# A change to a kernel

A Trainium2 kernel in raw Bass. Each change is traced through the code before it is run; then its result is given, and at the end why.

## The inputs

From the reference program:

~~~python
kernel_name = 'mk_decoder_postln_d1_seqx_r4_c3e902'
~~~

The reference program's inputs, by name, type and shape:

~~~text
x: float32 [8, 256, 512]
ctx_2048: float32 [8, 256, 512]
L0_attn_slope_rate: float32 [16, 1, 1]
L0_attn_Wqkv: float32 [6144, 512]
L0_attn_Wg: float32 [2048, 512]
L0_attn_norm_w: float32 [2048]
L0_attn_Wo: float32 [512, 2048]
L0_xattn_time_decay: float32 [512]
L0_xattn_time_first: float32 [512]
L0_ffn_w_fc: float32 [2048, 512]
L0_ffn_w_proj: float32 [512, 2048]
~~~

## The kernel

This version passes the check below. Parts that the changes do not touch are left out, as marked.

~~~python
from contextlib import ExitStack
import concourse.bass as bass
from concourse import mybir
P = 128
F32 = mybir.dt.float32
F32R = mybir.dt.float32r
F16 = mybir.dt.float16
ALU = mybir.AluOpType
ACT = mybir.ActivationFunctionType
AX_X = mybir.AxisListType.X
BATCH, SEQ, HID = 8, 256, 512
TOKENS = BATCH * SEQ
HEADS, DH = 16, 128
INNER = 2048
KT = HID // P
FT = INNER // P
GT = 512
GROUPS = TOKENS // GT
TILES = TOKENS // P
BT = SEQ // P
PROJ = 4
UNITS = HEADS * GROUPS
CHUNKS = 16
CW = KT * INNER * 2 // CHUNKS
LN_EPS = 1e-5
FFN_EPS = 1e-6
RMS_EPS = 1.1920928955078125e-07
X_SCALE = 64.0
# ... lines 29 to 35 stand in the diff
            return ctx.enter_context(nc.semaphore(name))
        def sb(name, shape, dt=F32, stack=ctx):
            return stack.enter_context(nc.sbuf_tensor(name, shape, dt))
        bank = [ctx.enter_context(nc.psum_tensor(f"bank{i}", [P, 512], F32)) for i in range(8)]
        resid = sb("resid", [P, TILES, HID])
        tern = sb("tern", [P, CHUNKS, CW], F16)
        ident = sb("ident", [P, P])
        ones = sb("ones", [P, P])
        neg_half = sb("neg_half", [P, TILES])
        neg_slope = sb("neg_slope", [P, HEADS])
# ... lines 46 to 50 left out
        ew = sb("ew", [P, KT])
        u_neg = sb("u_neg", [P, KT])
        u_min = sb("u_min", [P, KT])
# ... lines 54 to 96 left out
        p_lo = sb("p_lo", [P, 2, SEQ], F32R, att)
# ... lines 98 to 102 left out
        dist_i = o_sq[:, 0:SEQ].bitcast(mybir.dt.int32)
        att.close()
        ffn = ExitStack()
        x_in = sb("x_in", [P, BT, HID], F32, ffn)
# ... lines 107 to 128 stand in the diff
        sc_pr = sb("sc_pr", [P, BT], F32, ffn)
        hsum = sb("hsum", [P, BT, 4], F32, ffn)
        hsum_dump = sb("hsum_dump", [P, 4], F32, ffn)
        nmean = sb("nmean", [P, BT], F32, ffn)
        hssq = sb("hssq", [P, BT], F32, ffn)
        ffn.close()
# ... lines 135 to 140 left out
        wo_scaled, wo_hi_ok, wo_split = sem("wo_scaled"), sem("wo_hi_ok"), sem("wo_split")
# ... lines 142 to 144 left out
        projected, evacuated = sem("projected"), sem("evacuated")
        scored, masked_off, masked = sem("scored"), sem("masked_off"), sem("masked")
        v_turned, v_ready = sem("v_turned"), sem("v_ready")
# ... lines 148 to 156 left out
        dec_exp, ew_ok, states0 = sem("dec_exp"), sem("ew_ok"), sem("states0")
        bias_ok, aa0_ok = sem("bias_ok"), sem("aa0_ok")
# ... lines 159 to 161 left out
        x1_ok, x1_turned, key_ok = sem("x1_ok"), sem("x1_turned"), sem("key_ok")
        ek1_ok, ek2_ok, bv_ok, ev_ok = sem("ek1_ok"), sem("ek2_ok"), sem("bv_ok"), sem("ev_ok")
        den_ok, num_ok = sem("den_ok"), sem("num_ok")
        inv_ok, y_ok = sem("inv_ok"), sem("y_ok")
        scans_ok, r_ok, r_turned, x2_ok = sem("scans_ok"), sem("r_ok"), sem("r_turned"), sem("x2_ok")
# ... lines 167 to 171 left out
        col_done, col_ok = sem("col_done"), sem("col_ok")
        pr_done, pr_read, scfc_ok, out_ok, stored = sem("pr_done"), sem("pr_read"), sem("scfc_ok"), sem("out_ok"), sem("stored")
        PJ = bank[0:2]
        SC = bank[2:4]
        OT, VT = bank[4], bank[5]
        YB = bank[6:8]
        Q, K, V, G = range(PROJ)
        TR = bank[0:2]
        FC = bank[2:4]
        HT = bank[4:6]
        PR = bank[6:8]
# ... lines 183 to 185 left out
        def wait(eng, s, value):
            if not isinstance(value, int) or value > 0:
                eng.wait_ge(s, value)
# ... lines 189 to 266 left out
        def _(pe):
            mm = nc.tensor.matmul
            def project(h, g, j, fresh=False):
# ... lines 270 to 273 left out
                for kt in range(KT):
# ... lines 275 to 280 left out
                    last = mm(PJ[j % 2][:, :], b, c, start=False, stop=kt == KT - 1)
# ... lines 282 to 293 left out
            def mix(u):
                pe.wait_ge(v_ready, u + 1)
                pe.wait_ge(v_split, u + 1)
                wait(pe, squared, u)
                for b in range(2):
                    pe.wait_ge(masked, 2 * u + b + 1)
# ... lines 300 to 305 left out
                    last = mm(OT[:, o + P:o + SEQ], v_r[:, 2 * b + 1, :], probs[:, b, SEQ:SEQ + P],
                              start=False, stop=True)
                last.then_inc(mixed, 1)
            def turn_v(u):
                pe.wait_ge(evacuated, PROJ * u + V + 1)
                wait(pe, v_ready, u)
                for t in range(KT):
                    last = nc.tensor.transpose(VT[:, t * P:(t + 1) * P], v_t[:, t * P:(t + 1) * P], ident[:, :])
                last.then_inc(v_turned, 1)
            def output(h, u, tt):
                if tt == 0:
                    pe.wait_ge(u_ok, u + 1)
                    pe.wait_ge(wo_split, h + 1)
                wait(pe, y_added, 4 * u + tt - 1)
                c = slice(tt * P, (tt + 1) * P)
                mm(YB[tt % 2][:, :], u_hi[:, c], wo_hi[:, :], start=True, stop=False)
                mm(YB[tt % 2][:, :], u_hi[:, c], wo_lo[:, :], start=False, stop=False)
                mm(YB[tt % 2][:, :], u_lo[:, c], wo_hi[:, :], start=False, stop=True).then_inc(y_done, 1)
            def square_totals(g0, g1):
                for t in range(KT * g0, KT * g1):
# ... lines 326 to 332 stand in the diff
                    scores(u - 1, 0)
# ... lines 334 to 346 stand in the diff
                project(h, g, V)
                if lag1:
                    mix(u - 1)
                project(h, g, G)
                if final:
                    pe.wait_ge(rms_in_ok, 1)
                turn_v(u)
            pe.wait_ge(ident_ok, 1)
            for g in range(GROUPS):
                unit(0, g, g >= 1, g >= 2, fresh=True)
            with pe.Fori(1, ABS_HEADS + 1) as h:
                for g in range(GROUPS):
                    unit(h, g)
            pe.wait_ge(abs_two_ok, 1)
            pe.wait_ge(masked, 2 * (GROUPS * (ABS_HEADS + 1) - 1))
            mm(SC[0][:, 0:2], ones[:, :], abs_two[:, :], start=True, stop=True).then_inc(gamma_ok, 1)
            pe.wait_ge(thr_ok, 6)
            with pe.Fori(ABS_HEADS + 1, HEADS - 1) as h:
# ... lines 365 to 380 stand in the diff
                for t in range(BT):
                    for ct in range(KT):
                        last = nc.tensor.transpose(TR[t][:, ct * P:(ct + 1) * P], num[:, ct, t * P:(t + 1) * P],
                                                   ident[:, :])
                last.then_inc(r_turned, 1)
            def turn_x2(b, s):
                for t in range(BT):
                    pe.wait_ge(x2_ok, BT * b + t + 1)
                    wait(pe, gelu_ok, 4 * BT * b - 1 + t)
                    for kt in range(KT):
                        last = nc.tensor.transpose(FC[t][:, kt * P:(kt + 1) * P],
                                                   x2[:, s, t, kt * P:(kt + 1) * P], ident[:, :])
                    last.then_inc(xq_turned, 1)
            def fc(b, t, f):
# ... lines 395 to 400 left out
                wait(pe, gelu_ok, 4 * n + f - 1)
                for kt in range(KT):
# ... lines 403 to 405 left out
                    last = mm(FC[f % 2][:, :], xq_lo[:, t, kt, :], w, start=False, stop=kt == KT - 1)
                last.then_inc(fc_done, 1)
            def turn_h(b, t, j):
                m = 4 * (BT * b + t) + j
                pe.wait_ge(gelu_ok, m + 1)
                wait(pe, hql_ok, m - 1)
                for i in range(4):
                    k = 4 * j + i
                    last = nc.tensor.transpose(HT[j % 2][:, i * P:(i + 1) * P], hid[:, t, k * P:(k + 1) * P],
                                               ident[:, :])
                last.then_inc(hq_turned, 1)
            def proj(b, t, j0=0, j1=4):
                n = BT * b + t
                if j0 == 0:
                    wait(pe, pr_read, n - 1)
                for j in range(j0, j1):
                    pe.wait_ge(hqh_ok, 4 * n + j + 1)
                    pe.wait_ge(hql_ok, 4 * n + j + 1)
                    for k in range(4 * j, 4 * j + 4):
# ... lines 425 to 427 left out
                        last = mm(PR[t][:, :], hq_lo[:, t, k, :], w, start=False, stop=k == FT - 1)
                if j1 == 4:
                    last.then_inc(pr_done, 1)
            def row(b, s, next_row=True, second_row=True):
# ... lines 432 to 437 left out
                if next_row:
                    turn_back(b + 1)
                turn_h(b, 1, 0)
                turn_h(b, 1, 1)
                proj(b, 0, 2, 4)
                turn_h(b, 1, 2)
                turn_h(b, 1, 3)
# ... lines 445 to 451 stand in the diff
                pe.wait_ge(masked, 2 * UNITS)
                for k in range(FT):
                    c = KT * INNER + k * HID
                    last = mm(FC[1][:, :], ones16[:, :], tern[:, c // CW, c % CW:c % CW + HID],
# ... lines 456 to 478 stand in the diff
            pe.wait_ge(y_added, 4 * U)
            row(0, 0)
            with pe.Fori(0, (BATCH - 4) // 2) as i:
                row(2 * i + 1, 1)
# ... lines 483 to 487 left out
        def _(act):
            fn = nc.scalar.activation
            def decay(h):
                wait(act, masked, 2 * GROUPS * (h - 1))
                fn(decays[:, bass.ds(h & 1, 1), :], dist[:, :], ACT.Exp,
                   scale=neg_slope[:, bass.ds(h, 1)]).then_inc(decay_exp, 1)
            def split_x(g, kt):
                act.wait_ge(xraw_in[kt] if g == 0 else xraw_in[KT + g - 1], 16)
                fn(x_hi[:, g, kt, :], resid[:, 4 * g + kt, :], ACT.Copy).then_inc(x_hi_ok, 1)
            def evacuate(u, j):
                act.wait_ge(projected, PROJ * u + j + 1)
                if j in (Q, K):
                    wait(act, scored, 2 * u)
                    dst = (q_t, k_t)[j][:, :]
                elif j == V:
                    wait(act, v_turned, u)
                    dst = v_t[:, :]
                else:
                    wait(act, gate_done, u)
                    dst = g_t[:, :]
                src = PJ[j % 2][:, :]
                if j == G:
                    fn(dst, src, ACT.Tanh, scale=0.5).then_inc(evacuated, 1)
                else:
                    fn(dst, src, ACT.Silu).then_inc(evacuated, 1)
            def square(u):
                act.wait_ge(gate_done, u + 1)
                wait(act, sq_added, u)
                fn(o_sq[:, :], OT[:, :], ACT.Square).then_inc(squared, 1)
            def split_q(u):
                act.wait_ge(evacuated, PROJ * u + Q + 1)
                fn(q_hi[:, :], q_t[:, :], ACT.Copy).then_inc(q_hi_ok, 1)
            def split_k(u):
                act.wait_ge(evacuated, PROJ * u + K + 1)
                fn(k_hi[:, :, :], first_keys(k_t), ACT.Copy).then_inc(k_hi_ok, 1)
            def split_probs(u):
                for b in range(2):
                    act.wait_ge(masked_off, 2 * u + b + 1)
                    fn(p_hi[:, b, :], probs[:, b, 0:SEQ], ACT.Copy).then_inc(p_hi_ok, 1)
            def copy_v(u):
                act.wait_ge(v_turned, u + 1)
# ... lines 529 to 538 stand in the diff
                            split_probs(u - 1)
                    if j == K:
                        split_k(u)
                    if j == K and split:
                        for kt in range(KT):
                            split_x(split, kt)
                if lag1:
                    square(u - 1)
                evacuate(u, G)
                copy_v(u)
# ... lines 549 to 553 left out
            for g in range(GROUPS):
                unit(0, g, g >= 1, split=g + 1 if g < GROUPS - 1 else None)
                if g == 1:
                    decay(1)
                    act.wait_ge(small_in, 16 * 3)
                    fn(exp_dec[:, :], dec[:, :], ACT.Exp).then_inc(dec_exp, 1)
                    act.wait_ge(dec_exp, 1)
                    fn(ew[:, :], exp_dec[:, :], ACT.Exp, scale=-1.0).then_inc(ew_ok, 1)
            with act.Fori(1, HEADS - 1) as h:
                for g in range(GROUPS):
                    unit(h, g)
# ... lines 565 to 584 stand in the diff
                    fn(xq_hi[:, t, :, :], FC[t][:, :].rearrange("p (a b) -> p a b", a=KT), ACT.Copy,
                       scale=X_SCALE).then_inc(xqh_ok, 1)
            def gelu(b, t, f):
                n = BT * b + t
                if f == 0:
                    wait(act, hq_turned, 4 * (n - 1))
                act.wait_ge(fc_done, 4 * n + f + 1)
                fn(hid[:, t, f * 512:(f + 1) * 512], FC[f % 2][:, :], ACT.Gelu, scale=sc_fc[:, t:t + 1],
                   accum_out=hsum[:, t, f:f + 1]).then_inc(gelu_ok, 1)
            def mean(b, t):
                n = BT * b + t
                act.wait_ge(gelu_ok, 4 * n + 4)
                wait(act, pr_read, n - 1)
# ... lines 598 to 604 left out
            def result_norm(b):
                act.wait_ge(shift_ok[NO], b + 1)
                for t in range(BT):
                    fn(y_out[:, t, :], y_out[:, t, :], ACT.Identity, scale=rstd[:, NO, t:t + 1],
                       bias=nshift[:, NO, t:t + 1]).then_inc(out_ok, 1)
            def second_norm(b):
                act.wait_ge(shift_ok[NR], b + 1)
                for t in range(BT):
                    fn(x2[:, bass.ds(b & 1, 1), t, :], TR[t][:, :], ACT.Identity, scale=rstd_r[:, 0, t:t + 1],
                       bias=nshift[:, NR, t:t + 1]).then_inc(x2_ok, 1)
            def input_norm(b):
                act.wait_ge(shift_ok[NX], b)
                for t in range(BT):
                    fn(x1[:, t, :], x1[:, t, :], ACT.Identity, scale=rstd[:, NX, t:t + 1],
                       bias=nshift[:, NX, t:t + 1]).then_inc(x1_ok, 1)
            def split_h(b, t, j):
                n = BT * b + t
                if j == 0:
                    wait(act, pr_done, n - 1)
# ... lines 624 to 626 left out
            def row(b, first=False, next_row=True, second_row=True):
# ... lines 628 to 644 left out
                if second_row:
                    input_norm(b + 2)
                split_h(b, 1, 2)
                split_h(b, 1, 3)
# ... lines 649 to 665 stand in the diff
                row(b)
            row(BATCH - 2, second_row=False)
            row(BATCH - 1, next_row=False, second_row=False)
            result_norm(BATCH - 1)
        @block.vector
        def _(dve):
            v = nc.vector
            stt, tt, ts = v.scalar_tensor_tensor, v.tensor_tensor, v.tensor_scalar
            def split_w(h, j):
# ... lines 675 to 678 left out
                wait(dve, projected, PROJ * (GROUPS * h - 1) + j + 1)
# ... lines 680 to 684 left out
            def split_wo(h):
                dve.wait_ge(woraw_in, 16 * h + 16)
                wait(dve, y_done, 4 * GROUPS * h)
                ts(raw[:, 0, :], raw[:, 0, :], normw[:, bass.ds(h, 1)], 0.5, ALU.mult, ALU.mult).then_inc(wo_scaled, 1)
# ... lines 689 to 691 left out
                tt(wo_lo[:, :], raw[:, 0, :], wo_hi[:, :].bitcast(F32), ALU.subtract).then_inc(wo_split, 1)
            def mask(h, u, b):
                dve.wait_ge(scored, 2 * u + b + 1)
                wait(dve, mixed, u)
                hh = bass.ds(h & 1, 1)
                tt(probs[:, b, 0:SEQ], SC[b][:, 0:SEQ], decays[:, hh, :], ALU.mult).then_inc(masked_off, 1)
                tt(probs[:, b, SEQ:SEQ + P], SC[b][:, SEQ:SEQ + P], decays[:, hh, 0:P], ALU.mult).then_inc(masked, 1)
            def split_q(u):
                dve.wait_ge(q_hi_ok, u + 1)
                wait(dve, scored, 2 * u)
                tt(q_lo[:, :], q_t[:, :], q_hi[:, :].bitcast(F32), ALU.subtract).then_inc(q_split, 1)
            def split_k(u):
                dve.wait_ge(k_hi_ok, u + 1)
                tt(k_lo[:, :, :], first_keys(k_t), k_hi[:, :, :].bitcast(F32), ALU.subtract).then_inc(k_split, 1)
            def split_v(u):
                dve.wait_ge(v_ready, u + 1)
# ... lines 708 to 714 left out
            def add_y(u, g, t):
                dve.wait_ge(y_done, 4 * u + t + 1)
                if t == 0:
                    wait(dve, y_added, 4 * u)
                tt(resid[:, 4 * g + t, :], resid[:, 4 * g + t, :], YB[t % 2][:, :], ALU.add).then_inc(y_added, 1)
            def gate(u):
                dve.wait_ge(mixed, u + 1)
                dve.wait_ge(evacuated, PROJ * u + G + 1)
                stt(gated[:, :], g_t[:, :], 1.0, OT[:, :], ALU.add, ALU.mult).then_inc(gate_done, 1)
                wait(dve, y_done, 4 * u)
                dve.wait_ge(gate_done, u + 1)
                v.tensor_copy(u_hi[:, :], gated[:, :]).then_inc(u_hi_ok, 1)
                dve.wait_ge(u_hi_ok, u + 1)
                tt(u_lo[:, :], gated[:, :], u_hi[:, :].bitcast(F32), ALU.subtract).then_inc(u_ok, 1)
            def split_x(g, kt):
# ... lines 730 to 736 stand in the diff
                    dve.wait_ge(decays_ok, h + 1)
                if lag1:
                    mask(h1, u - 1, 0)
                    mask(h1, u - 1, 1)
                    split_v(u - 1)
                if g == 0 and lag1:
                    split_w(h, G)
                if lag2:
                    add_y(u - 2, (g - 2) % GROUPS, 0)
                    add_y(u - 2, (g - 2) % GROUPS, 1)
                if lag1:
                    split_probs(u - 1)
                split_q(u)
                if lag2:
                    add_y(u - 2, (g - 2) % GROUPS, 2)
                    add_y(u - 2, (g - 2) % GROUPS, 3)
                split_k(u)
                if split:
                    for kt in range(KT):
                        split_x(split, kt)
                if final:
                    mean_squares(0, 1)
# ... lines 759 to 764 stand in the diff
            ts(neg_slope[:, :], slope_in[:, :], -1.0, None, ALU.mult).then_inc(dve_const, 1)
            split_w(0, Q)
            for kt in range(KT):
                split_x(0, kt)
            for j in (K, V, G):
# ... lines 770 to 772 left out
            for g in range(GROUPS):
                if g >= 2:
                    dve.wait_ge(x_zeroed, g - 1)
                unit(0, g, g >= 1, g >= 2, split=g + 1 if g < GROUPS - 1 else None)
            for j in (Q, K, V):
                split_w(1, j)
            dve.wait_ge(x_zeroed, GROUPS)
# ... lines 780 to 786 stand in the diff
                    if g == GROUPS - 1 and not last:
                        for j in (Q, K, V):
                            split_w(h + 1, j)
            with dve.Fori(1, ABS_HEADS + 1) as h:
                def magnitude(g):
                    c = 4 * h - 4 + g
                    dve.wait_ge(fraw_in, 16 * c + 16)
                    v.tensor_reduce(abs_sum[:, bass.ds(c, 1)], w_raw[:, :], axis=AX_X, op=ALU.add,
# ... lines 795 to 797 left out
            v.tensor_reduce(abs_two[:, :], abs_sum[:, :].rearrange("p (a b) -> p a b", a=2), axis=AX_X,
                            op=ALU.add).then_inc(abs_two_ok, 1)
            dve.wait_ge(gamma_ok, 1)
            half_n = 0.5 / (HID * INNER)
            for k in range(2):
# ... lines 803 to 805 left out
                ts(cols, src, sign * half_n, sign * 0.5 * FFN_EPS, ALU.mult, ALU.add).then_inc(thr_ok, 1)
            n_w = HID * INNER
            ts(w_fc_scale[:, :], SC[0][:, 0:1], -1.0 / (n_w * X_SCALE), None, ALU.mult).then_inc(thr_ok, 1)
            ts(h_inv[:, :], SC[0][:, 0:1], 1.0 / (n_w * H_SCALE), FFN_EPS / H_SCALE, ALU.mult,
               ALU.add).then_inc(thr_ok, 1)
            dve.wait_ge(thr_ok, 4)
            v.reciprocal(h_scale[:, :], h_inv[:, :]).then_inc(thr_ok, 1)
            ts(w_pr_scale[:, :], SC[0][:, 1:2], -1.0 / n_w, h_inv[:, 0:1], ALU.mult, ALU.mult).then_inc(thr_ok, 1)
# ... lines 814 to 832 left out
            def link(ins):
                ins.then_inc(dstep, 1)
                dve.wait_ge(dstep, steps.next())
# ... lines 836 to 844 left out
            def variances(k, eps):
# ... lines 846 to 848 left out
                ts(var_e[:, k, 1:2], mv[:, k, 1, 1:2], eps, None, ALU.add).then_inc(var_ok[k], 1)
            def shift(k, b):
                dve.wait_ge(rstd_ok[k], b + 1)
                stt(nshift[:, k, :], mv[:, k, :, 0], -1.0, rstd[:, k, :], ALU.mult, ALU.mult).then_inc(shift_ok[k], 1)
            def input_sum(b):
                dve.wait_ge(xin_in, 16 * b + 16)
                wait(dve, x1_turned, b)
                for t in range(BT):
                    i = bass.ds(BT * b + t, 1)
                    last = step(stt(x1[:, t, :], resid[:, i, :], rms[:, i], x_in[:, t, :], ALU.mult, ALU.add))
                after(last)
                after(bn(NX, 0, x1[:, 0, :]))
                bn(NX, 1, x1[:, 1, :])
                variances(NX, LN_EPS)
            def first_input_norm():
                dve.wait_ge(rstd_ok[NX], 1)
                for t in range(BT):
# ... lines 866 to 872 stand in the diff
                for c in range(KT):
                    bb_state(b, c)
# ... lines 875 to 885 stand in the diff
                for t in range(BT):
                    dve.wait_ge(xqh_ok, BT * b + t + 1)
                    stt(xq_lo[:, t, :, :], FC[t][:, :].rearrange("p (a b) -> p a b", a=KT), X_SCALE, xq_hi[:, t, :, :],
                        ALU.mult, ALU.subtract).then_inc(xql_ok, 1)
            def split_h(b, t, j):
                dve.wait_ge(hqh_ok, 4 * (BT * b + t) + j + 1)
                stt(hq_lo[:, t, 4 * j:4 * j + 4, :], HT[j % 2][:, :].rearrange("p (a b) -> p a b", a=4),
                    h_scale[:, 0:1], hq_hi[:, t, 4 * j:4 * j + 4, :], ALU.mult, ALU.subtract).then_inc(hql_ok, 1)
            def second_stats(b):
                dve.wait_ge(r_turned, b + 1)
                after(bn(NR, 0, TR[0][:, :]))
                bn(NR, 1, TR[1][:, :])
                for t in range(BT):
                    aggregate(NR, t)
                    step(ts(var_r[:, 0, t:t + 1], mv[:, NR, t, 1:2], LN_EPS, None, ALU.add))
                    last = ts(var_r[:, 1, t:t + 1], mv[:, NR, t, 1:2], 1.0 + FFN_EPS, FFN_EPS * LN_EPS, ALU.mult,
                              ALU.add)
                    if t == 0:
                        step(last)
                last.then_inc(var_ok[NR], 1)
            def second_shift(b):
                dve.wait_ge(rstd_ok[NR], b + 1)
                stt(nshift[:, NR, :], mv[:, NR, :, 0], -1.0, rstd_r[:, 0, :], ALU.mult,
                    ALU.mult).then_inc(shift_ok[NR], 1)
                return step(tt(sc_x[:, :], var_r[:, 0, :], rstd_r[:, 0, :], ALU.mult))
            def fc_scale(b, root):
                after(root)
                link(tt(sc_x[:, :], sc_x[:, :], rstd_r[:, 1, :], ALU.mult))
                wait(dve, gelu_ok, 4 * BT * b)
                ts(sc_fc[:, :], sc_x[:, :], w_fc_scale[:, 0:1], None, ALU.mult).then_inc(scfc_ok, 1)
            def result(b, t, s):
# ... lines 917 to 919 left out
                if t == 0:
                    wait(dve, stored, 16 * b)
# ... lines 922 to 925 left out
            def row(b, s, first=False, next_row=True, second_row=True):
# ... lines 927 to 950 left out
                if next_row:
                    root = second_shift(b + 1)
# ... lines 953 to 958 left out
                ts(var_e[:, NH, :], hssq[:, :], 1.0 / INNER, FFN_EPS, ALU.mult, ALU.add).then_inc(var_ok[NH], 1)
                split_h(b, 1, 2)
                split_h(b, 1, 3)
                if next_row:
                    split_x2(b + 1)
                dve.wait_ge(rstd_ok[NH], b + 1)
                link(ts(sc_pr[:, :], rstd[:, NH, :], w_pr_scale[:, 0:1], None, ALU.mult))
                after(result(b, 0, s))
                bn(NO, 0, y_out[:, 0, :])
            def mean_squares(g0, g1):
                n = 1 if g0 == 0 else 2
# ... lines 970 to 985 stand in the diff
            ts(u_neg[:, :], fst[:, :], -1.0, 0.0, ALU.mult, ALU.min).then_inc(bias_ok, 1)
            ts(u_min[:, :], fst[:, :], 0.0, None, ALU.min).then_inc(bias_ok, 1)
            dve.wait_ge(ew_ok, 1)
            head(HEADS - 1, lambda g: None)
            U = UNITS
            mask(HEADS - 1, U - 1, 0)
# ... lines 992 to 1016 stand in the diff
            row(0, 0, first=True)
            s1 = steps.n
            row_steps = 24
# ... lines 1020 to 1034 left out
        def _(pool):
            g_ = nc.gpsimd
            g_.memset(ident[:, :], 0.0).then_inc(pool_const, 1)
            g_.memset(ones[:, :], 1.0).then_inc(pool_const, 1)
            g_.memset(ones16[:, :], 1.0).then_inc(pool_const, 1)
            g_.memset(neg_half[:, :], -0.5).then_inc(pool_const, 1)
            g_.memset(sq_sum[:, :, :], 0.0).then_inc(pool_const, 1)
            g_.iota(dist_i, [[1, SEQ]], 0, -1).then_inc(dist_ok, 1)
            pool.wait_ge(dist_ok, 1)
            g_.tensor_scalar(dist[:, :], dist_i, 0.0, None, ALU.max).then_inc(dist_ok, 1)
# ... lines 1045 to 1050 left out
            def cut_decay(h):
                pool.wait_ge(decay_exp, h + 1)
                d = decays[:, bass.ds(h & 1, 1), 0:P]
                g_.tensor_tensor(d, d, tri[:, :], ALU.mult).then_inc(decays_ok, 1)
            def clear(g):
                pool.wait_ge(x_lo_ok, KT * (g + 1))
                g_.memset(resid[:, 4 * g:4 * g + 4, :], 0.0).then_inc(x_zeroed, 1)
            def add_squares(u, g):
                pool.wait_ge(squared, u + 1)
                wait(pool, sq_added, u - GROUPS + 1)
                g_.tensor_tensor(sq_sum[:, g, :], sq_sum[:, g, :], o_sq[:, :], ALU.add).then_inc(sq_added, 1)
            cut_decay(0)
            for g in range(GROUPS):
                clear(g)
                if g >= 1:
                    add_squares(g - 1, g - 1)
                if g == 1:
                    cut_decay(1)
            add_squares(GROUPS - 1, GROUPS - 1)
            with pool.Fori(1, HEADS - 1) as h:
                for g in range(GROUPS):
# ... lines 1072 to 1079 stand in the diff
                g_.tensor_tensor(rms[:, c], rms_in[:, c], neg_half[:, c], ALU.pow).then_inc(rms_ok, 1)
            rms_root(0, 1)
            def root(k, b):
                pool.wait_ge(var_ok[k], b + 1)
                g_.tensor_tensor(rstd[:, k, :], var_e[:, k, :], neg_half[:, 0:BT], ALU.pow).then_inc(rstd_ok[k], 1)
            def second_root(b):
                pool.wait_ge(var_ok[NR], b + 1)
                g_.tensor_tensor(rstd_r[:, :, :], var_r[:, :, :], neg_half[:, 0:2 * BT].rearrange("p (a b) -> p a b", a=2),
                                 ALU.pow).then_inc(rstd_ok[NR], 1)
            def weighted(b):
                pool.wait_ge(ctx_in, 16 * b + 16)
                pool.wait_ge(ek1_ok, KT * b + KT)
                wait(pool, scans_ok, 2 * KT * b)
                g_.tensor_tensor(t1[:, :, :], ek1[:, :, :], val[:, :, :], ALU.mult).then_inc(bv_ok, 1)
                g_.tensor_copy(aa[:, :, 0:1], val[:, :, 0:1]).then_inc(aa0_ok, 1)
                pool.wait_ge(ek2_ok, KT * b + KT)
                g_.tensor_tensor(t2[:, :, :], ek2[:, :, :], val[:, :, :], ALU.mult).then_inc(ev_ok, 1)
            def numerator(b):
                wait(pool, r_turned, b)
                pool.wait_ge(scans_ok, 2 * KT * (b + 1))
                pool.wait_ge(aa0_ok, b + 1)
                pool.wait_ge(ev_ok, b + 1)
# ... lines 1102 to 1114 stand in the diff
                    weighted(b + 1)
                    denominator(b + 1)
                    numerator(b + 1)
                if not first:
                    root(NO, b - 1)
                if next_row:
                    fraction(b + 1, 0)
                    fraction(b + 1, 1)
                if second_row:
                    root(NX, b + 2)
                if next_row:
# ... lines 1126 to 1140 stand in the diff
            row(BATCH - 2, second_row=False)
            row(BATCH - 1, next_row=False, second_row=False)
            root(NO, BATCH - 1)
def kernel(x, ctx_2048, L0_attn_slope_rate, L0_attn_Wqkv, L0_attn_Wg, L0_attn_norm_w, L0_attn_Wo,
# ... lines 1145 to 1175 left out
~~~

## The check

Each version is built for the chip and then run in the instruction-level simulator with its race detector on. The run must end, and the outputs must be finite and agree with the reference within bounds. A version can fail by a data race, a semaphore race, a deadlock, NaN or inf, wrong values, a read of memory that it has not written, or a refusal by the build. The simulator fills memory that was never written with NaN and refuses most reads of bytes that still belong to an earlier tile. The race detector takes semaphore waits and drains, with what follows from them, as order. Queue order serves between TensorE's matmuls and transposes, except in the row-tile case below; on another engine it does not order a compute instruction's write after an earlier compute instruction's read, whatever the distance. It also counts as data races, when nothing orders them, two engines on one PSUM bank and 32-partition quadrant, reads included; two matmuls from different row tiles of one tiling mode into one bank and quadrant; and two Pool instructions in which different Q7 cores both read or both write the same 16 partitions, the cores being counted from each operand's start partition. A wait on an engine's compute instruction covers its earlier compute instructions. Most reads of SBUF or PSUM bytes last written under another tensor's name are refused, padding included.

## Change 1, to the kernel above

~~~diff
--- before.py
+++ after.py
@@ -29,7 +29,6 @@
 H_SCALE = 8.0
 ABS_HEADS = 4
 TERN_HEADS = 8
-SQ = SEQ + 1
 def decoder_layer(nc, x_t, x_rows, ctx_t, w_heads, slopes, norm_w, decay, first, w_ffn, out):
     with ExitStack() as ctx:
         def sem(name):
@@ -107,22 +106,22 @@
         x1 = sb("x1", [P, BT, HID], F32, ffn)
         val = sb("val", [P, KT, SEQ], F32, ffn)
         key = sb("key", [P, KT, SEQ], F32, ffn)
-        aa = sb("aa", [P, KT, SQ], F32, ffn)
-        bb = sb("bb", [P, KT, SQ], F32, ffn)
+        x2 = sb("x2", [P, 2, BT, HID], F32, ffn)
+        y_out = sb("y_out", [P, BT, HID], F32, ffn)
+        xq_hi = sb("xq_hi", [P, BT, KT, P], F16, ffn)
+        xq_lo = sb("xq_lo", [P, BT, KT, P], F16, ffn)
         ek1 = sb("ek1", [P, KT, SEQ], F32, ffn)
         ek2 = sb("ek2", [P, KT, SEQ], F32, ffn)
+        num = sb("num", [P, KT, SEQ], F32, ffn)
+        den = sb("den", [P, KT, SEQ], F32, ffn)
+        aa = sb("aa", [P, KT, SEQ], F32, ffn)
+        bb = sb("bb", [P, KT, SEQ], F32, ffn)
+        hid_sq = sb("hid_sq", [P, INNER], F32, ffn)
         t1 = sb("t1", [P, KT, SEQ], F32, ffn)
         t2 = sb("t2", [P, KT, SEQ], F32, ffn)
-        num = sb("num", [P, KT, SEQ], F32, ffn)
-        den = sb("den", [P, KT, SEQ], F32, ffn)
-        x2 = sb("x2", [P, 2, BT, HID], F32, ffn)
-        xq_hi = sb("xq_hi", [P, BT, KT, P], F16, ffn)
-        xq_lo = sb("xq_lo", [P, BT, KT, P], F16, ffn)
         hid = sb("hid", [P, BT, INNER], F32, ffn)
-        hid_sq = sb("hid_sq", [P, INNER], F32, ffn)
         hq_hi = sb("hq_hi", [P, BT, FT, P], F16, ffn)
         hq_lo = sb("hq_lo", [P, BT, FT, P], F16, ffn)
-        y_out = sb("y_out", [P, BT, HID], F32, ffn)
         col_sum = sb("col_sum", [P, HID], F32, ffn)
         sc_x = sb("sc_x", [P, BT], F32, ffn)
         sc_fc = sb("sc_fc", [P, BT], F32, ffn)
@@ -326,7 +325,16 @@
                     last = mm(VT[:, t:t + 1], sq_sum[:, t // 4, (t % 4) * P:(t % 4 + 1) * P], ones[:, 0:1],
                               start=True, stop=True)
                 last.then_inc(sq_total, 1)
-            def unit(h, g, lag1=True, lag2=True, fresh=False, final=False):
+            def turn_x1(b, to):
+                pe.wait_ge(x1_ok, BT * b + BT)
+                wait(pe, x2_ok, BT * b)
+                for ct in range(KT):
+                    for t in range(BT):
+                        o = (ct % 2) * SEQ + t * P
+                        last = nc.tensor.transpose(to[ct // 2][:, o:o + P], x1[:, t, ct * P:(ct + 1) * P],
+                                                   ident[:, :])
+                last.then_inc(x1_turned, 1)
+            def unit(h, g, lag1=True, lag2=True, fresh=False, final=False, turn=False):
                 u = GROUPS * h + g
                 before2 = h if g >= 2 else h - 1
                 if lag1:
@@ -334,13 +342,16 @@
                     scores(u - 1, 1)
                 if final:
                     pe.wait_ge(sq_added, UNITS - 3)
-                    pe.wait_ge(v_ready, UNITS - 1)
+                    pe.wait_ge(v_ready, UNITS - 2)
                     square_totals(0, 1)
                 project(h, g, Q, fresh)
                 if lag2:
                     output(before2, u - 2, 0)
                     output(before2, u - 2, 1)
                 project(h, g, K)
+                if turn:
+                    pe.wait_ge(masked, 2 * u)
+                    turn_x1(0, SC)
                 if lag2:
                     output(before2, u - 2, 2)
                     output(before2, u - 2, 3)
@@ -365,16 +376,7 @@
                 for g in range(GROUPS):
                     unit(h, g)
             for g in range(GROUPS):
-                unit(HEADS - 1, g, final=g == GROUPS - 1)
-            def turn_x1(b):
-                pe.wait_ge(x1_ok, BT * b + BT)
-                wait(pe, x2_ok, BT * b)
-                for ct in range(KT):
-                    for t in range(BT):
-                        o = (ct % 2) * SEQ + t * P
-                        last = nc.tensor.transpose(TR[ct // 2][:, o:o + P], x1[:, t, ct * P:(ct + 1) * P],
-                                                   ident[:, :])
-                last.then_inc(x1_turned, 1)
+                unit(HEADS - 1, g, final=g == GROUPS - 2, turn=g == GROUPS - 1)
             def turn_back(b):
                 pe.wait_ge(r_ok, 2 * b + 2)
                 pe.wait_ge(key_ok, 2 * b + 2)
@@ -445,7 +447,7 @@
                 if next_row:
                     turn_x2(b + 1, 1 - s)
                 if second_row:
-                    turn_x1(b + 2)
+                    turn_x1(b + 2, TR)
                 proj(b, 1)
             def column_sums():
                 pe.wait_ge(terned, CHUNKS)
@@ -456,23 +458,25 @@
                               start=k == 0, stop=k == FT - 1)
                 last.then_inc(col_done, 1)
             U = UNITS
+            pe.wait_ge(key_ok, 2)
             scores(U - 1, 0)
             scores(U - 1, 1)
-            pe.wait_ge(evacuated, PROJ * U)
-            turn_x1(0)
             for tt in range(4):
                 output(HEADS - 1, U - 2, tt)
+            column_sums()
             mix(U - 1)
-            for tt in range(4):
+            pe.wait_ge(evacuated, PROJ * U)
+            turn_back(0)
+            for tt in range(2):
                 output(HEADS - 1, U - 1, tt)
+            pe.wait_ge(col_ok, 1)
+            turn_x2(0, 0)
+            for tt in range(2, 4):
+                output(HEADS - 1, U - 1, tt)
+            turn_x1(1, TR)
             pe.wait_ge(sq_added, U)
             pe.wait_ge(v_ready, U)
             square_totals(1, GROUPS)
-            column_sums()
-            turn_back(0)
-            pe.wait_ge(col_ok, 1)
-            turn_x2(0, 0)
-            turn_x1(1)
             pe.wait_ge(gate_done, U)
             pe.wait_ge(squared, U)
             pe.wait_ge(rms_in_ok, 2)
@@ -529,10 +533,29 @@
                 wait(act, mixed, u)
                 fn(v_hi[:, :, :], first_keys(VT), ACT.Copy).then_inc(v_hi_ok, 1)
                 fn(v_r[:, :, :], VT[:, :].rearrange("p (a b) -> p a b", a=KT), ACT.Copy).then_inc(v_ready, 1)
-            def unit(h, g, lag1=True, split=None):
+            def copy_key(b, turned):
+                act.wait_ge(x1_turned, b + 1)
+                wait(act, r_ok, 2 * b)
+                for c in range(2):
+                    fn(key[:, 2 * c:2 * c + 2, :], turned[c][:, :].rearrange("p (a b) -> p a b", a=2),
+                       ACT.Copy).then_inc(key_ok, 1)
+            def exps(b):
+                act.wait_ge(key_ok, 2 * b + 2)
+                wait(act, num_ok, b)
+                for c in range(KT):
+                    fn(ek1[:, c, :], key[:, c, :], ACT.Exp, bias=u_neg[:, c:c + 1]).then_inc(ek1_ok, 1)
+                for c in range(KT):
+                    fn(ek2[:, c, :], key[:, c, :], ACT.Exp, bias=u_min[:, c:c + 1]).then_inc(ek2_ok, 1)
+            def unit(h, g, lag1=True, split=None, first_row=False):
                 u = GROUPS * h + g
                 for j in (Q, K, V):
                     evacuate(u, j)
+                    if j == K and first_row:
+                        split_k(u)
+                        copy_key(0, SC)
+                        act.wait_ge(bias_ok, 2)
+                        exps(0)
+                        continue
                     if j == Q:
                         split_q(u)
                         if lag1:
@@ -565,20 +588,7 @@
                     if g == 1:
                         decay(h + 1)
             for g in range(GROUPS):
-                unit(HEADS - 1, g)
-            def copy_key(b):
-                act.wait_ge(x1_turned, b + 1)
-                wait(act, r_ok, 2 * b)
-                for c in range(2):
-                    fn(key[:, 2 * c:2 * c + 2, :], TR[c][:, :].rearrange("p (a b) -> p a b", a=2),
-                       ACT.Copy).then_inc(key_ok, 1)
-            def exps(b):
-                act.wait_ge(key_ok, 2 * b + 2)
-                wait(act, num_ok, b)
-                for c in range(KT):
-                    fn(ek1[:, c, :], key[:, c, :], ACT.Exp, bias=u_neg[:, c:c + 1]).then_inc(ek1_ok, 1)
-                for c in range(KT):
-                    fn(ek2[:, c, :], key[:, c, :], ACT.Exp, bias=u_min[:, c:c + 1]).then_inc(ek2_ok, 1)
+                unit(HEADS - 1, g, first_row=g == GROUPS - 1)
             def split_x2(b):
                 for t in range(BT):
                     act.wait_ge(xq_turned, BT * b + t + 1)
@@ -649,17 +659,14 @@
                 if next_row:
                     split_x2(b + 1)
                 if second_row:
-                    copy_key(b + 2)
+                    copy_key(b + 2, TR)
                     exps(b + 2)
             split_probs(UNITS - 1)
-            act.wait_ge(bias_ok, 2)
-            copy_key(0)
-            exps(0)
             square(UNITS - 1)
             second_norm(0)
             input_norm(1)
             split_x2(0)
-            copy_key(1)
+            copy_key(1, TR)
             exps(1)
             row(0, first=True)
             with act.Fori(1, BATCH - 2) as b:
@@ -730,7 +737,7 @@
                 dve.wait_ge(x_hi_ok, KT * g + kt + 1)
                 tt(x_lo[:, g, kt, :], resid[:, 4 * g + kt, :], x_hi[:, g, kt, :].bitcast(F32),
                    ALU.subtract).then_inc(x_lo_ok, 1)
-            def unit(h, g, lag1=True, lag2=True, split=None, final=False):
+            def unit(h, g, lag1=True, lag2=True, split=None, final=False, first_row=False):
                 u = GROUPS * h + g
                 h1 = h if g >= 1 else h - 1
                 if g == 1:
@@ -759,6 +766,9 @@
                     dve.wait_ge(rms_ok, 1)
                     input_sum(0)
                     first_input_norm()
+                if first_row:
+                    dve.wait_ge(states0, 1)
+                    bb_states(0)
                 if lag1:
                     gate(u - 1)
             dve.wait_ge(slopes_in, 16)
@@ -780,7 +790,7 @@
             def head(h, after_unit):
                 last = isinstance(h, int) and h == HEADS - 1
                 for g in range(GROUPS):
-                    unit(h, g, final=last and g == GROUPS - 1)
+                    unit(h, g, final=last and g == GROUPS - 2, first_row=last and g == GROUPS - 1)
                     if g == 1:
                         split_wo(h)
                     after_unit(g)
@@ -866,7 +876,7 @@
                     ts(x1[:, t, :], x1[:, t, :], mv[:, NX, t, 0:1], rstd[:, NX, t:t + 1], ALU.subtract,
                        ALU.mult).then_inc(x1_ok, 1)
             def bb_state(b, c):
-                v.tensor_tensor_scan(bb[:, c, 1:SQ], ew[:, c:c + 1].broadcast_to([P, SEQ]), ek1[:, c, :], 0.0,
+                v.tensor_tensor_scan(bb[:, c, 1:SEQ], ew[:, c:c + 1].broadcast_to([P, SEQ - 1]), ek1[:, c, 0:SEQ - 1], 0.0,
                                      ALU.mult, ALU.add).then_inc(scans_ok, 1)
             def bb_states(b):
                 dve.wait_ge(ek1_ok, KT * b + KT)
@@ -875,11 +885,11 @@
             def aa_states(b):
                 dve.wait_ge(bv_ok, b + 1)
                 for c in range(KT):
-                    v.tensor_tensor_scan(aa[:, c, 1:SQ], ew[:, c:c + 1].broadcast_to([P, SEQ]), t1[:, c, :], 0.0,
+                    v.tensor_tensor_scan(aa[:, c, 1:SEQ], ew[:, c:c + 1].broadcast_to([P, SEQ - 1]), t1[:, c, 0:SEQ - 1], 0.0,
                                          ALU.mult, ALU.add).then_inc(scans_ok, 1)
             def invert(b, half):
                 if half == 0:
-                    dve.wait_ge(den_ok, b)
+                    dve.wait_ge(den_ok, b + 1)
                 c = slice(2 * half, 2 * half + 2)
                 v.reciprocal(den[:, c, :], den[:, c, :]).then_inc(inv_ok, 1)
             def split_x2(b):
@@ -970,16 +980,6 @@
                 dve.wait_ge(sq_total, n)
                 c = slice(KT * g0, KT * g1)
                 ts(rms_in[:, c], VT[:, c], 1.0 / INNER, RMS_EPS, ALU.mult, ALU.add).then_inc(rms_in_ok, 1)
-            def first_fraction():
-                dve.wait_ge(ek2_ok, KT)
-                dve.wait_ge(scans_ok, 2 * KT)
-                link(tt(den[:, :, :], bb[:, :, 0:SEQ], ek2[:, :, :], ALU.add))
-                for t in range(2):
-                    add_y(UNITS - 1, (UNITS - 1) % GROUPS, t)
-                link(v.reciprocal(den[:, :, :], den[:, :, :]))
-                dve.wait_ge(num_ok, 1)
-                link(tt(num[:, :, :], num[:, :, :], den[:, :, :], ALU.mult))
-                tt(num[:, :, :], num[:, :, :], key[:, :, :], ALU.add).then_inc(r_ok, 2)
             def scale_columns():
                 dve.wait_ge(col_done, 1)
                 ts(col_sum[:, :], FC[1][:, :], h_scale[:, 0:1], None, ALU.mult).then_inc(col_ok, 1)
@@ -992,25 +992,26 @@
             mask(HEADS - 1, U - 1, 1)
             split_v(U - 1)
             split_probs(U - 1)
+            invert(0, 0)
             for t in range(2):
                 add_y(U - 2, (U - 2) % GROUPS, t)
-            dve.wait_ge(states0, 1)
-            bb_states(0)
+            invert(0, 1)
             for t in range(2, 4):
                 add_y(U - 2, (U - 2) % GROUPS, t)
             aa_states(0)
             gate(U - 1)
-            first_fraction()
+            scale_columns()
+            input_sum(1)
+            second_stats(0)
+            root = second_shift(0)
+            shift(NX, 1)
+            fc_scale(0, root)
+            for t in range(2):
+                add_y(U - 1, (U - 1) % GROUPS, t)
+            split_x2(0)
             for t in range(2, 4):
                 add_y(U - 1, (U - 1) % GROUPS, t)
             mean_squares(1, GROUPS)
-            scale_columns()
-            second_stats(0)
-            root = second_shift(0)
-            input_sum(1)
-            fc_scale(0, root)
-            shift(NX, 1)
-            split_x2(0)
             dve.wait_ge(rms_ok, 2)
             dve.wait_ge(y_added, 4 * UNITS)
             dve.wait_ge(col_ok, 1)
@@ -1072,8 +1073,7 @@
                     add_squares(GROUPS * h + g, g)
                     if g == 0:
                         cut_decay(h + 1)
-            for g in range(GROUPS - 2):
-                add_squares(GROUPS * (HEADS - 1) + g, g)
+            add_squares(GROUPS * (HEADS - 1), 0)
             def rms_root(g0, g1):
                 pool.wait_ge(rms_in_ok, 1 if g0 == 0 else 2)
                 c = slice(KT * g0, KT * g1)
@@ -1102,13 +1102,14 @@
                 g_.tensor_tensor(num[:, :, :], aa[:, :, 0:SEQ], t2[:, :, :], ALU.add).then_inc(num_ok, 1)
             def denominator(b):
                 pool.wait_ge(scans_ok, 2 * KT * b + KT)
+                pool.wait_ge(ek2_ok, KT * b + KT)
                 g_.tensor_tensor(den[:, :, :], bb[:, :, 0:SEQ], ek2[:, :, :], ALU.add).then_inc(den_ok, 1)
             def fraction(b, half):
                 c = slice(2 * half, 2 * half + 2)
-                pool.wait_ge(inv_ok, 2 * (b - 1) + half + 1)
+                pool.wait_ge(inv_ok, 2 * b + half + 1)
                 pool.wait_ge(num_ok, b + 1)
                 g_.tensor_tensor(num[:, c, :], num[:, c, :], den[:, c, :], ALU.mult).then_inc(y_ok, 1)
-                pool.wait_ge(y_ok, 2 * (b - 1) + half + 1)
+                pool.wait_ge(y_ok, 2 * b + half + 1)
                 g_.tensor_tensor(num[:, c, :], num[:, c, :], key[:, c, :], ALU.add).then_inc(r_ok, 1)
             def row(b, first=False, next_row=True, second_row=True):
                 if next_row:
@@ -1126,15 +1127,20 @@
                     second_root(b + 1)
                 root(NH, b)
             root(NX, 0)
+            add_squares(UNITS - 3, 1)
+            pool.wait_ge(projected, PROJ * (UNITS - 1))
+            g_.memset(bb[:, :, 0:1], 1.0).then_inc(states0, 1)
+            denominator(0)
+            pool.wait_ge(wo_split, HEADS)
+            weighted(0)
             add_squares(UNITS - 2, GROUPS - 2)
-            pool.wait_ge(projected, PROJ * UNITS)
-            g_.memset(bb[:, :, 0:1], 1.0).then_inc(states0, 1)
-            weighted(0)
             numerator(0)
+            fraction(0, 0)
+            fraction(0, 1)
+            root(NX, 1)
+            second_root(0)
             add_squares(UNITS - 1, GROUPS - 1)
             rms_root(1, GROUPS)
-            second_root(0)
-            root(NX, 1)
             row(0, first=True)
             with pool.Fori(1, BATCH - 2) as b:
                 row(b)
~~~

### Trace

1. Hunks in order.
- `SQ` goes; `aa`, `bb` become SEQ wide, and the `ffn` buffers are reordered.
- PE: `turn_x1(b, to)` moves above `unit`; `final` uses `v_ready` UNITS-2; `turn` transposes into SC; `final` moves to g=2; the tail is reordered.
- ACT: `copy_key(b, turned)` and `exps` move up and run in unit 63 (`first_row`).
- DVE: unit 63 runs `bb_states(0)`; scans are shortened; `invert` waits `den_ok` b+1; `first_fraction` goes; the tail is reordered.
- Pool: `add_squares(60, 0)` only before `rms_root`; `inv_ok`/`y_ok` thresholds shift by 2; `denominator` waits `ek2_ok`; prologue reordered.

2. Layout in bytes per partition. x_in, x1, val, key: 0-16K. x2 16-24K, y_out 24-28K, xq 28-32K. ek1, ek2 32-40K, num, den 40-48K, aa, bb 48-56K, hid_sq 56-64K, t1, t2 64-72K, then hid, hq, col_sum at 106496. The total shrinks. The attention allocations beneath (54 to 96) are left out. The sizes fit `x_hi[:, g, ...]` and `x_lo` of 8K per group: group 0 under x_in/x1 and ek1/ek2, group 1 under val/key and num/den, group 2 under x2 and aa/bb, group 3 under y_out/xq and hid_sq. This is an inference only.

3. Unit 62, `final`. Is group 0 complete? Its last unit is 60; `add_squares(60, 0)` brings `sq_added` to 61 = UNITS-3, which PE awaits. `v_ready` 62 means unit 61 was copied out of VT. DVE has run `add_y(60, 0..3)` before `mean_squares(0, 1)`, so resid tiles 0-3 are final. `rms_ok` 1 follows `rms_in_ok` and therefore covers those adds. `pe.wait_ge(rms_in_ok, 1)` stands before `turn_v(62)`. The body of `split_v` is partly left out; its VT use, if any, is not visible.

4. Can unit 62 stall? DVE waits `rstd_ok[NX]` 1; Pool reaches `root(NX, 0)` after `rms_root(0, 1)` with no need of `gate(61)`. `add_squares(61, 1)` comes after and needs `square(61)`, which needs `gate(61)`; DVE gets there after `first_input_norm`. The `x_in` DMA's own gate is left out; a threshold through `projected` 252 could still be met, since `project(62, G)` needs only `evacuated` of K.

5. Unit 63, SC. `pe.wait_ge(masked, 2 * u)` is 126: both masks of unit 62 are over, so banks 2 and 3 are free. `x1_ok` is 2 already. `copy_key(0, SC)` waits `x1_turned` 1 and reads; PE's `pe.wait_ge(key_ok, 2)` precedes `scores(63)`. That line orders the ACT reads against the rewrite.

6. Does ACT's `continue` lose work? At j=K it has run `evacuate` and `split_k`; the skipped remainder would only repeat `split_k` or split x with split=None. `evacuated` still counts 256. `bias_ok` 2 is incremented before `head(HEADS - 1)` on DVE.

7. Cycle in unit 63? DVE waits `states0` (Pool: `projected` 252, after `add_squares(61)`), then `ek1_ok` 4. ACT needs `x1_turned`, PE needs masked 126, and DVE did that at the start of the unit. `split_k(63)` on DVE waits `k_hi_ok` 64, issued before `copy_key`. PE's outputs of unit 61 need `gate(61)` and adds already queued earlier on DVE. Then V is evacuated after `exps(0)`, `mix(62)` runs, `gate(62)` follows. The chain advances.

8. Fraction 0. Pool: memset bb column 0, `denominator(0)` at scans 4 and `ek2_ok` 4, `wo_split` 16 (given after unit 61), `weighted(0)`, `add_squares(62)`, `numerator(0)` at scans 8. DVE: `invert(0, 0)` at `den_ok` 1, `aa_states(0)` at `bv_ok` 1. The `fraction` halves wait `inv_ok` 1, 2, then `y_ok` 1, 2, giving `r_ok` 2. For b=1 they become 3, 4, and for b=7 15, 16; `den_ok` is 8. Counts agree with the extra first round. Reads: columns 1..255 come from the scans, column 0 from the memset or `val`; nothing reads column 256, and `t1` and `ek1` are read to 254.

9. Is bb rewritten for b=1 under `denominator(0)`? DVE already waited `den_ok` 1. For aa, `bv_ok` 2 comes after `numerator(0)` on Pool. For ek1/ek2, `exps(1)` waits `num_ok` 1, which follows `denominator(0)`, `scans_ok` 8 and `ev_ok`. For key, `copy_key(1, TR)` waits `r_ok` 2. Each reuse has its wait.

10. PE tail. `output(62, tt)` needs `y_added` 247..250; DVE's adds stand between the two inverts, and `den_ok` needs no such output. `column_sums` waits masked 128 before writing bank 3. `mix(63)` needs `squared` 63. `evacuated` 256 frees banks 0 and 1 for `turn_back(0)`. Outputs 0 and 1 of unit 63 need `y_added` 251, 252, then `col_ok` 1 guards bank 3. `turn_x2(0, 0)` needs `x2_ok`; outputs 2 and 3 need 253, 254, which DVE adds before `split_x2(0)`.

11. DVE tail against Pool: `input_sum(1)` gives `var_ok[NX]` 2, Pool's `root(NX, 1)` goes first, then `second_root(0)` after `second_stats(0)`. `second_shift(0)` waits the latter, `shift(NX, 1)` the former. ACT runs `second_norm(0)`, `input_norm(1)`, `split_x2(0)`. PE's `turn_x1(1, TR)` waits `x2_ok` 2 and `x1_ok` 4, so the TR reads of DVE (behind `var_ok`) and ACT are over. `input_sum(1)` reads tiles 2 and 3, which belong to group 0, so `rms_ok` 1 suffices. The order matches on all three queues.

12. Last square totals: `add_squares(63)` follows `second_root(0)`, `square(63)` precedes `second_norm(0)` on ACT. PE waits `sq_added` 64 after `turn_x1(1, TR)`, and `mean_squares(1, GROUPS)` is after all adds. Nothing earlier on Pool needs `rms_in_ok` 2.

13. Removed waits. `first_fraction` held `ek2_ok`, now in `denominator`, and `num_ok`, now in `fraction`. Its `link` calls only shift the Python step counter. The Pool wait on `projected` falls from 256 to 252, so unit 63 may still be projecting; bb, aa, den must not lie on group 3 or the weights. By step 2 they do not, on the inferred layout.

14. Does `col_sum` or `sc_x`, now written before unit 63's outputs, lie under `u_hi`, `u_lo`, `wo_hi` or `wo_lo`? And t1/t2 under live weights? The deciding allocations are left out; Pool's `wo_split` wait fits `raw` beneath t1/t2.

15. Weighing: no printed cycle, unguarded bank or stale count was found. The riskiest new access is `turn_x1(0, SC)` inside unit 63, closed by `pe.wait_ge(masked, 2 * u)` before and `pe.wait_ge(key_ok, 2)` after. The remaining doubt is the unseen overlay and the DMA gates; a race there would be the first failure. A pass is forecast.

Verdict before the run: it passes the check (chance of passing: 71 in 100).

### Result

The version passed the check. It also gave the right result on a Trainium2 chip.

## Why change 1 passed

A near version failed with a data race:

~~~text
RaceCondition: Single-core race (core 0)
READ(ek2) without proper synchronization with prior op WRITE(ek2) which is Activation instruction #737, but this READ is only synchronized with Activation instructions through #736.
Prior Instruction I-4219 : ACT Activation out=[dt.float32@ek2_set:[[1024, 128], [1, 256]]] in=[dt.float32@key_set:[[1024, 128], [1, 256]], dt.float32@u_min_set:[[4, 128], [1, 1]], 1, 0] func=ActivationFunctionType.Exp  update:S[ek2_ok]++1
[cut]
~~~

From that version to this one:

~~~diff
--- before.py
+++ after.py
@@ -1103,4 +1103,5 @@
             def denominator(b):
                 pool.wait_ge(scans_ok, 2 * KT * b + KT)
+                pool.wait_ge(ek2_ok, KT * b + KT)
                 g_.tensor_tensor(den[:, :, :], bb[:, :, 0:SEQ], ek2[:, :, :], ALU.add).then_inc(den_ok, 1)
             def fraction(b, half):
~~~

The easiest place to break was Pool's first `denominator(0)`, which adds `bb` and `ek2`. Its `pool.wait_ge(scans_ok, 2 * KT * b + KT)` reaches back only through the DVE scans to `dve.wait_ge(ek1_ok, KT * b + KT)`. In `exps`, ACT issues four `ek1` instructions and then four `ek2` instructions, so that chain ends at the last `ek1`.

In `row`, `weighted(b + 1)` waits `ek2_ok` before `denominator(b + 1)`. The new prologue puts `denominator(0)` ahead of `weighted(0)`, and the deleted `first_fraction`, with `dve.wait_ge(ek2_ok, KT)`, no longer does this sum. The added `pool.wait_ge(ek2_ok, KT * b + KT)`, value 4 at b=0, closes the gap.

The near version lacks only that line. Its message has `WRITE(ek2)` as Activation #737, biased by `u_min` and incrementing `ek2_ok`, with the read synchronized only through #736: likely the first `ek2` write and the last `ek1` write. The reader is cut off; it is likely the add in `denominator(0)`.

The rule comes from the check: a wait on an engine's compute instruction covers its earlier compute instructions, not its later ones. The passing version ran clean and was right on the chip; the near one has no chip run shown.

The trace in hindsight. The forecast was right. Step 8, "`denominator(0)` at scans 4 and `ek2_ok` 4", with step 13's move of `ek2_ok`, decides it; step 8 lists `denominator(0)` before `weighted(0)`, but does not say that this order is why the wait is needed; step 15 ranks `turn_x1(0, SC)` riskiest.

False: step 13, "`link` calls only shift the Python step counter": `link` emits `ins.then_inc(dstep, 1)` and `dve.wait_ge(dstep, steps.next())`. Step 10, "DVE's adds stand between the two inverts": loose rather than false, since only tiles 0 and 1 do, which is enough for `y_added` 250, and 2 and 3 follow `invert(0, 1)`. Step 8, "`t1` and `ek1` are read to 254": `weighted` reads `ek1` through 255.

Steps 2, 13 and 14 rest on left-out allocations, step 4 on unseen DMA gates and `project` lines, step 3 on unseen `split_v`. The result settles these doubts for this version.

To carry over. When a change runs a consumer ahead of the call whose wait also covered it, or drops the routine holding that wait, list each operand's producer and check that the remaining waits reach that operand's last write; a wait reaching one ACT instruction does not cover the next.
